# SBUF allocation order of the split operand tensors, and an extra zero matmul on the tensor engine at the head of the seven-product adjacency step

A Trainium2 kernel in raw Bass, reviewed for correctness before it was run.

## The reference

~~~python
import numpy as np
import jax
import jax.numpy as jnp
def _softmax(x, axis=-1):
    return jax.nn.softmax(x, axis=axis)
def _gelu(x):
    return jax.nn.gelu(x, approximate=True)
def _silu(x):
    return jax.nn.silu(x)
def _sigmoid(x):
    return jax.nn.sigmoid(x)
def _layernorm(x, axis=-1, eps=1e-05):
    m = jnp.mean(x, axis=axis, keepdims=True)
    v = jnp.var(x, axis=axis, keepdims=True)
    return (x - m) / jnp.sqrt(v + eps)
def _scatter_add(tgt, idx, src, axis=0):
    return tgt.at[idx].add(src)
def _segment_sum(src, seg, n):
    return jax.ops.segment_sum(src, seg, n)
kernel_name = 'mk_adj_resnorm_d2_adj_r2_34768e'
def setup_inputs(seed: int=0):
    np.random.seed(seed)
    _w = jnp.asarray
    def _rec_inputs():
        import jax
        import jax.numpy as jnp
        _gk = jax.random.key(seed)
        x = -0.0003929 + 0.9999 * jax.random.normal(jax.random.fold_in(_gk, 1), (16, 512, 256), jnp.float32)
        _w = (1.0 + jnp.arange(512, dtype=jnp.float32)) ** (-0.5)
        _w = _w / _w.mean()
        _pij = jnp.clip(0.00390625 * _w[:, None] * _w[None, :], 0.0, 1.0)
        _a = jax.random.uniform(jax.random.fold_in(_gk, 2), (16, 512, 512)) < _pij
        _a = jnp.logical_or(_a, jnp.eye(512, dtype=bool))
        _af = _a.astype(jnp.float32)
        _af = _af * jax.random.uniform(jax.random.fold_in(_gk, 3), (16, 512, 512), jnp.float32, 0.05, 1)
        adj = _af
        return (x, adj)
    x, adj = _rec_inputs()
    def _L0_gnn_setup():
        import jax, jax.numpy as jnp
        import numpy as np
        B, N, C_IN, C_OUT = (8, 2048, 256, 256)
        key = jax.random.key(seed)
        k1, k2, k3, k4 = jax.random.split(key, 4)
        node_features = jax.random.normal(k1, (B, N, C_IN), dtype=jnp.float32)
        adj_matrix = jax.random.uniform(k2, (B, N, N), dtype=jnp.float32)
        W = jax.random.normal(k3, (C_IN, C_OUT), dtype=jnp.float32) / np.sqrt(C_IN)
        b = jax.random.normal(k4, (C_OUT,), dtype=jnp.float32) * 0.01
        return {'node_features': node_features, 'adj_matrix': adj_matrix, 'W': W, 'b': b}
    _L0_gnn_all = _L0_gnn_setup()
    _L0_gnn_in = {k: v for k, v in _L0_gnn_all.items() if k in ('W', 'b')}
    del _L0_gnn_all
    def _L1_gnn_setup():
        import jax, jax.numpy as jnp
        import numpy as np
        B, N, F_IN, F_HID, F_OUT = (32, 512, 256, 256, 256)
        def _gcn_layer(x, adj, W, b):
            support = jnp.einsum('bnf,fh->bnh', x, W)
            return jnp.einsum('bnm,bmh->bnh', adj, support) + b
        key = jax.random.key(seed)
        ks = jax.random.split(key, 8)
        def xavier(k, fan_in, fan_out):
            bound = float(np.sqrt(6.0 / (fan_in + fan_out)))
            return jax.random.uniform(k, (fan_in, fan_out), jnp.float32, -bound, bound)
        return {'batch_graph': jax.random.normal(ks[0], (B, N, F_IN), jnp.float32), 'adj': jax.random.uniform(ks[1], (B, N, N), jnp.float32), 'W1': xavier(ks[2], F_IN, F_HID), 'b1': jnp.zeros((F_HID,), jnp.float32), 'W2': xavier(ks[3], F_HID, F_HID), 'b2': jnp.zeros((F_HID,), jnp.float32), 'W3': xavier(ks[4], F_HID, F_OUT), 'b3': jnp.zeros((F_OUT,), jnp.float32)}
    _L1_gnn_all = _L1_gnn_setup()
    _L1_gnn_in = {k: v for k, v in _L1_gnn_all.items() if k in ('W1', 'b1', 'W2', 'b2', 'W3', 'b3')}
    del _L1_gnn_all
    return {'x': x, 'adj': adj, 'L0_gnn_W': _L0_gnn_in['W'], 'L0_gnn_b': _L0_gnn_in['b'], 'L1_gnn_W1': _L1_gnn_in['W1'], 'L1_gnn_b1': _L1_gnn_in['b1'], 'L1_gnn_W2': _L1_gnn_in['W2'], 'L1_gnn_b2': _L1_gnn_in['b2'], 'L1_gnn_W3': _L1_gnn_in['W3'], 'L1_gnn_b3': _L1_gnn_in['b3']}
def reference(x, adj, L0_gnn_W, L0_gnn_b, L1_gnn_W1, L1_gnn_b1, L1_gnn_W2, L1_gnn_b2, L1_gnn_W3, L1_gnn_b3):
    import jax
    import jax.numpy as jnp
    def _L0_gnn_ref(node_features, adj_matrix, W, b):
        import jax, jax.numpy as jnp
        import numpy as np
        B, N, C_IN, C_OUT = (8, 2048, 256, 256)
        num_neighbours = adj_matrix.sum(axis=-1, keepdims=True)
        h = jnp.einsum('bni,io->bno', node_features, W) + b
        h = jnp.einsum('bnm,bmo->bno', adj_matrix, h)
        return h / num_neighbours
    def _L1_gnn_ref(batch_graph, adj, W1, b1, W2, b2, W3, b3):
        import jax, jax.numpy as jnp
        import numpy as np
        B, N, F_IN, F_HID, F_OUT = (32, 512, 256, 256, 256)
        def _gcn_layer(x, adj, W, b):
            support = jnp.einsum('bnf,fh->bnh', x, W)
            return jnp.einsum('bnm,bmh->bnh', adj, support) + b
        x = jax.nn.relu(_gcn_layer(batch_graph, adj, W1, b1))
        x = jax.nn.relu(_gcn_layer(x, adj, W2, b2))
        out = _gcn_layer(x, adj, W3, b3)
        return out
    x = _layernorm(x + _L0_gnn_ref(x, adj, L0_gnn_W, L0_gnn_b), axis=-1)
    x = _layernorm(x + _L1_gnn_ref(x, adj, L1_gnn_W1, L1_gnn_b1, L1_gnn_W2, L1_gnn_b2, L1_gnn_W3, L1_gnn_b3), axis=-1)
    return x
_drawn_inputs = setup_inputs
def setup_inputs(seed=0):
    import zlib
    import numpy as np
    out = dict(_drawn_inputs(seed))
    spreads = {'L1_gnn_b1': (0.0, 0.1), 'L1_gnn_b2': (0.0, 0.1), 'L1_gnn_b3': (0.0, 0.1)}
    factors = {'L0_gnn_b': 4.781}
    for name, (base, spread) in spreads.items():
        noise = np.random.default_rng([zlib.crc32(name.encode()), seed]).standard_normal(out[name].shape)
        drawn = base * np.exp(spread * noise) if base else spread * noise
        out[name] = jnp.asarray(drawn.astype(out[name].dtype))
    for name, factor in factors.items():
        out[name] = (out[name] * factor).astype(out[name].dtype)
    return out
~~~

## The kernel before

This version passed the check below.

Parts that the change does not touch are left out, as marked.

~~~python
from contextlib import ExitStack
import concourse.bass as bass
from concourse import mybir
ALU = mybir.AluOpType
ACT = mybir.ActivationFunctionType
F32 = mybir.dt.float32
F32R = mybir.dt.float32r
P = 128
RING = 3
DMA = 16
EPS = 1e-5
ONES = 2
H_ROW = 320
WARM = 18
def build(nc, xT, x, adjT, adj, w0, w123, b03, b12, out):
    NB = x.shape[0]
    T = x.shape[2]
    F = x.shape[3]
    KF = F // P
    N = T * P
    TURNS = (NB - 1) // RING
    assert NB == TURNS * RING + 1
    with ExitStack() as ctx:
        def sb(name, shape, dt):
            return ctx.enter_context(nc.sbuf_tensor(name, shape, dt))
        def sem(name):
            return ctx.enter_context(nc.semaphore(name))
        xT_raw = sb("xT_raw", [P, T, F], F32)
        x_raw = sb("x_raw", [P, T, F], F32)
        adj_raw = sb("adj_raw", [P, T, N], F32)
        adj_rows = sb("adj_rows", [P, T, N], F32)
        w_raw = sb("w_raw", [P, 4, KF, F], F32)
        b03_all = sb("b03_all", [P, 2 * F], F32)
        b0_all, b3_all = b03_all[:, 0:F], b03_all[:, F:2 * F]
        b12_col = sb("b12_col", [P, 16], F32)
        b1_col, b2_col = b12_col[:, 0:KF], b12_col[:, KF:2 * KF]
        zeros = sb("zeros", [P, F], F32R)
        eps_col = sb("eps_col", [P, 1], F32)
        sqrt_eps = sb("sqrt_eps", [P, 1], F32)
        def pair(name, shape):
            return sb(name + "_hi", shape, F32R), sb(name + "_lo", shape, F32R)
        w_both = sb("w_both", [P, 4, KF, 2, F], F32R)
        w_hi, w_lo = w_both[:, :, :, 0, :], w_both[:, :, :, 1, :]
        adj_hi, adj_lo = pair("adj", [P, RING, T, N])
        x1_hi, x1_lo = pair("x1", [P, T, F])
        s2_hi, s2_lo = pair("s2", [P, T, F])
        S_hi, S_lo = pair("S", [P, 4, 2, P])
        inv_rows = sb("inv_rows", [P, T], F32)
        std1 = sb("std1", [P, T], F32)
        xT_hi, xT_lo = pair("xT", [P, T, F])
        T_hi, T_lo = pair("T", [P, 4, 2, N // 2])
        x2_hi, x2_lo = pair("x2", [P, KF, N])
        x3_hi, x3_lo = x2_hi, x2_lo
        s3_hi, s3_lo = pair("s3", [P, T, F])
        h_hi, h_lo = pair("h", [P, T, H_ROW])
        h_half = sb("h_half", [P, F], F32)
        s3_half = sb("s3_half", [P, F], F32)
        xb = sb("xb", [P, T, F], F32)
        v1 = sb("v1", [P, T, F], F32)
        x1 = sb("x1", [P, T, F], F32)
        x1b = sb("x1b", [P, RING, T, F], F32)
        v2 = sb("v2", [P, T, F], F32)
        S_raw = sb("S_raw", [P, 4, 2, P], F32)
        rows = sb("rows", [P, T], F32)
        stats1 = sb("stats1", [P, T, 6], F32)
        stats2 = sb("stats2", [P, T, 6], F32)
        moments1 = sb("moments1", [P, T, 2], F32)
        moments2 = sb("moments2", [P, T, 2], F32)
        std2 = sb("std2", [P, T], F32)
        rstd1 = sb("rstd1", [P, T], F32)
        shift1 = sb("shift1", [P, T], F32)
        rstd2 = sb("rstd2", [P, T], F32)
        bank_b = [ctx.enter_context(nc.psum_tensor(f"bank_b{j}", [P, 512], F32)) for j in range(T)]
        bank_a = [ctx.enter_context(nc.psum_tensor(f"bank_a{j}", [P, 512], F32)) for j in range(T)]
        w0_loaded = sem("w0_loaded")
        w123_loaded = sem("w123_loaded")
        b03_loaded = sem("b03_loaded")
        b12_loaded = sem("b12_loaded")
        xT1_loaded = sem("xT1_loaded")
        xT_loaded = sem("xT_loaded")
        x_loaded = sem("x_loaded")
        adj_loaded = [sem(f"adj_half{n}_loaded") for n in range(2)]
        adj1_loaded = [sem(f"adj1_half{n}_loaded") for n in range(2)]
        adj_tile_split = [[sem(f"adj{i}_tile{k}_split") for k in range(T)] for i in range(2)]
        x1_tile_split = [sem(f"x1_tile{k}_split") for k in range(T)]
        shift1_ready = sem("shift1_ready")
        x1_loaded = sem("x1_loaded")
        rows_loaded = sem("rows_loaded")
        rows_ready = sem("rows_ready")
        inv_rows_ready = sem("inv_rows_ready")
        stored = sem("stored")
        eps_set = sem("eps_set")
        zeros_set = sem("zeros_set")
        ones_set = sem("ones_set")
        w_hi_ready = sem("w_hi_ready")
        w123_split = [sem(f"w{n}_split") for n in range(1, 4)]
        w0_hi_ready = sem("w0_hi_ready")
        w0_split = sem("w0_split")
        xT_hi_ready = sem("xT_hi_ready")
        xT_split = sem("xT_split")
        adj_hi_ready = sem("adj_hi_ready")
        adj_split = sem("adj_split")
        xb_ready = sem("xb_ready")
        p0_done = sem("p0_done")
        p1_done = sem("p1_done")
        p2_done = sem("p2_done")
        m1_done, m2_done, m6_done, m5_done, m3_done = [sem(f"m{i}_done") for i in (1, 2, 6, 5, 3)]
        m1_copied = sem("m1_copied")
        c11_added = sem("c11_added")
        w_ready = sem("w_ready")
        u_ready = sem("u_ready")
        v_ready = sem("v_ready")
        c2_added = sem("c2_added")
        c12_added = sem("c12_added")
        S_ready = sem("S_ready")
        S_hi_ready = sem("S_hi_ready")
        S_split = sem("S_split")
        T_ready = sem("T_ready")
        T_hi_ready = sem("T_hi_ready")
        T_split = sem("T_split")
        p3_done = sem("p3_done")
        p4_done = sem("p4_done")
        p5_done = sem("p5_done")
        p6_done = sem("p6_done")
        p7_done = sem("p7_done")
        h_joined = sem("h_joined")
        s3_joined = sem("s3_joined")
        h_second_half = sem("h_second_half")
        s3_second_half = sem("s3_second_half")
        h_hi_ready = sem("h_hi_ready")
        h_split = sem("h_split")
        inv_ready = sem("inv_ready")
        v1_ready = sem("v1_ready")
        stats1_ready = sem("stats1_ready")
        moments1_ready = sem("moments1_ready")
        std1_ready = sem("std1_ready")
        rstd1_ready = sem("rstd1_ready")
        x1_ready = sem("x1_ready")
        x1b_ready = sem("x1b_ready")
        x1_hi_ready = sem("x1_hi_ready")
        x1_split = sem("x1_split")
        g_hi_ready = sem("g_hi_ready")
        g_split = sem("g_split")
        x2_hi_ready = sem("x2_hi_ready")
        x2_split = sem("x2_split")
        s2_hi_ready = sem("s2_hi_ready")
        s2_split = sem("s2_split")
        x3_hi_ready = sem("x3_hi_ready")
        x3_split = sem("x3_split")
        s3_hi_ready = sem("s3_hi_ready")
        s3_split = sem("s3_split")
        v2_ready = sem("v2_ready")
        stats2_ready = sem("stats2_ready")
        moments2_ready = sem("moments2_ready")
        std2_ready = sem("std2_ready")
        rstd2_ready = sem("rstd2_ready")
        y_ready = sem("y_ready")
        def at(batch, per, n):
            turn, r = batch
            return turn * (RING * per) + (r * per + n)
        def v2_of(batch):
            return v1 if batch is LAST else v2
        def before(batch, n=1):
            return batch[0], batch[1] - n
        def slot(batch):
            return batch[1] % RING
        FIRST, LAST = (0, 0), (TURNS - 1, RING)
        second = before(FIRST, -1)
        def three_passes(pe, acc, st, mv, start, stop):
            pe.matmul(acc, st[0], mv[0], start=start, stop=False)
            pe.matmul(acc, st[0], mv[1], start=False, stop=False)
            return pe.matmul(acc, st[1], mv[0], start=False, stop=stop)
        adj1_raw = adj_rows
        xT1_raw, x1_raw = v2, S_raw.rearrange("p a b c -> p a (b c)")
        T_raw = w_raw
        S3, S1, S2, S4 = range(4)
# ... lines 177 to 185 left out
        m2, m3, m4, m7 = c11, c12, c21, c22
        m6, m5, m1 = [bank_b[j][:, right] for j in range(1, T)]
        m1_copy, u, v, w = [xb[:, j, :] for j in range(T)]
        def bank_g(batch):
            return bank_b[0:2] if batch is FIRST else bank_a[2:4]
        def bank_x2(batch):
            return bank_b[2:4] if batch is FIRST else bank_a[0:2]
        def bank_s2(batch):
            return bank_b if batch is FIRST else bank_a
        def bank_v1(batch):
            return bank_a if batch is second else bank_b
        s3_last_hi, s3_last_lo = h_hi[:, :, 0:F], h_lo[:, :, 0:F]
        block = ctx.enter_context(nc.Block())
# ... lines 199 to 224 left out
                for k in range(half * T // 2, (half + 1) * T // 2):
                    sp.wait_ge(adj_tile_split[0][k], 1)
            def third_rows_free():
                for k in range(T):
                    sp.wait_ge(adj_tile_split[1][k], 1)
            load(2, third_adj_free, third_rows_free)
            with sp.Fori(3, NB) as i:
                load(i, lambda half: sp.wait_ge(T_ready, (i - 2) * 4),
                     lambda: sp.wait_ge(rows_ready, i * T))
                sp.wait_ge(y_ready, (i - 2) * T)
                sp.dma_start(out[i - 3], v2[:, :, :]).then_inc(stored, DMA)
            for b in (NB - 3, NB - 2):
                sp.wait_ge(y_ready, (b + 1) * T)
                sp.dma_start(out[b], v2[:, :, :]).then_inc(stored, DMA)
            for j in range(T):
                sp.wait_ge(y_ready, (NB - 1) * T + j + 1)
                sp.dma_start(out[NB - 1, :, j, :], v2_of(LAST)[:, j, :]).then_inc(stored, DMA)
            sp.wait_ge(stored, (1 + NB - 1 + T) * DMA)
        @block.tensor
        def _(pe):
            def xw_product(done, bank, st, n, ready, side_by_side=False):
                for j in range(T):
                    ready(j)
                    for k in range(KF):
                        hi, lo = st[0](k, j), st[1](k, j)
                        mv = w_hi[:, n, k, :], w_lo[:, n, k, :]
                        if side_by_side and j == 0 and k == 0:
                            pe.matmul(bank[j][:, 0:2 * F], hi, w_both[:, n, k, :, :], start=True, stop=False)
                            mm = pe.matmul(bank[j][:, 0:F], lo, mv[0], start=False, stop=False)
                        else:
                            mm = three_passes(pe, bank[j][:, 0:F], (hi, lo), mv, k == 0, k == KF - 1)
                    mm.then_inc(done, 1)
            def columns(t):
                return lambda k, j: t[:, k, j * P:(j + 1) * P]
            def features(t):
                return lambda k, j: t[:, j, k * P:(k + 1) * P]
            def p0(nxt, reader, read, banks=bank_b):
                def ready(j):
                    if j % (T // 2) == 0:
                        pe.wait_ge(xT_split, at(nxt, 2, j // (T // 2) + 1))
                    if reader is not None:
                        pe.wait_ge(reader, at(read, T, j + 1))
                xw_product(p0_done, banks, (features(xT_hi), features(xT_lo)), 0, ready,
                           side_by_side=reader is not None)
            def warm_up():
                pe.wait_ge(zeros_set, 1)
                for _ in range(WARM):
                    pe.matmul(bank_a[T - 1][:, 0:F], zeros[:, 0:P], zeros[:, :], start=True, stop=True)
            def p0_first():
                for j in range(T):
                    half = j // (T // 2)
                    pe.wait_ge(xT_hi_ready, half + 1)
                    for k in range(KF):
                        pe.matmul(bank_b[j][:, 0:F], features(xT_hi)(k, j), w_hi[:, 0, k, :], start=k == 0, stop=False)
                    pe.wait_ge(w0_split, 1)
                    for k in range(KF):
                        pe.matmul(bank_b[j][:, 0:F], features(xT_hi)(k, j), w_lo[:, 0, k, :], start=False, stop=False)
                    pe.wait_ge(xT_split, half + 1)
                    for k in range(KF):
                        mm = pe.matmul(bank_b[j][:, 0:F], features(xT_lo)(k, j), w_hi[:, 0, k, :],
                                       start=False, stop=k == KF - 1)
                    mm.then_inc(p0_done, 1)
            def p1_first(tiles):
                for k in range(T):
                    pe.wait_ge(h_split, max(k + 1, len(tiles)))
                    pe.wait_ge(adj_tile_split[0][k], 1)
                    for j in tiles:
                        cols = slice(j * P, (j + 1) * P)
                        mm = three_passes(pe, bank_b[j][:, 0:F + ONES],
                                          (adj_hi[:, 0, k, cols], adj_lo[:, 0, k, cols]),
                                          (h_hi[:, k, 0:F + ONES], h_lo[:, k, 0:F + ONES]), k == 0, k == T - 1)
                        if k == T - 1:
                            mm.then_inc(p1_done, 1)
            def p2_first(tiles):
                for k in tiles:
                    pe.wait_ge(x1_tile_split[k], 1)
                    for f in range(KF):
                        cols = slice(f * P, (f + 1) * P)
                        mm = three_passes(pe, bank_g(FIRST)[f][:, :], (x1_hi[:, k, cols], x1_lo[:, k, cols]),
                                          (adj_hi[:, 0, k, :], adj_lo[:, 0, k, :]), k == 0, k == T - 1)
                        if k == T - 1:
                            mm.then_inc(p2_done, 1)
            def p1(new, tiles=range(T)):
                if new is not second:
                    pe.wait_ge(h_split, at(new, T, T))
                    pe.wait_ge(adj_split, at(new, T, -T))
                s = slot(new)
                width = F + ONES if new is second else F
                for j in tiles:
                    cols = slice(j * P, (j + 1) * P)
                    for k in range(T):
                        if new is second and j == 0:
                            pe.wait_ge(h_split, at(new, T, k + 1))
                            pe.wait_ge(adj_tile_split[1][k], 1)
                        mm = three_passes(pe, bank_v1(new)[j][:, 0:width],
                                          (adj_hi[:, s, k, cols], adj_lo[:, s, k, cols]),
                                          (h_hi[:, k, 0:width], h_lo[:, k, 0:width]), k == 0, k == T - 1)
                    mm.then_inc(p1_done, 1)
            def adj_product_T(batch, done, banks, st, split):
                s = slot(batch)
                for f in range(KF):
                    cols = slice(f * P, (f + 1) * P)
                    for k in range(T):
                        if f == 0:
                            pe.wait_ge(split, at(batch, T, k + 1))
                        mm = three_passes(pe, banks[f][:, :], (st[0][:, k, cols], st[1][:, k, cols]),
                                          (adj_hi[:, s, k, :], adj_lo[:, s, k, :]), k == 0, k == T - 1)
                    mm.then_inc(done, 1)
            def p2(new):
                adj_product_T(new, p2_done, bank_a[2:4], (x1_hi, x1_lo), x1_split)
            def p2_by_seven(new):
                s = slot(new)
                low, high = range(0, 2), range(2, 4)
                def x1_block(f, tiles):
                    cols = slice(f * P, (f + 1) * P)
                    return [(x1_hi[:, k, cols], x1_lo[:, k, cols]) for k in tiles]
                def S_block(i):
                    return [(S_hi[:, i, k, :], S_lo[:, i, k, :]) for k in range(2)]
                def adj_block(tiles, side):
                    return [(adj_hi[:, s, k, side], adj_lo[:, s, k, side]) for k in tiles]
                def T_block(i):
                    return [(T_hi[:, i, k, :], T_lo[:, i, k, :]) for k in range(2)]
                def product(acc, st, mv):
                    three_passes(pe, acc, st[0], mv[0], True, False)
                    return three_passes(pe, acc, st[1], mv[1], False, True)
                pe.wait_ge(x1_split, at(new, T, 2))
                product(m1, x1_block(0, low), adj_block(low, left)).then_inc(m1_done, 1)
                pe.wait_ge(x1_split, at(new, T, T))
                product(m2, x1_block(0, high), adj_block(high, left)).then_inc(m2_done, 1)
                pe.wait_ge(T_split, at(new, 4, 4 - 8))
                pe.wait_ge(S_split, at(new, 4, 1 - 8))
                product(m7, S_block(S3), T_block(T3))
                product(m4, x1_block(1, high), T_block(T4))
                pe.wait_ge(S_split, at(new, 4, 2 - 8))
                product(m6, S_block(S2), T_block(T2)).then_inc(m6_done, 1)
                pe.wait_ge(S_split, at(new, 4, 3 - 8))
                pe.wait_ge(c11_added, at(new, 1, -1))
                product(m3, S_block(S4), adj_block(high, right)).then_inc(m3_done, 1)
                pe.wait_ge(S_split, at(new, 4, 4 - 8))
                product(m5, S_block(S1), T_block(T1)).then_inc(m5_done, 1)
            def p3(new, by_seven=False):
                g_hi, g_lo = g_of(new)
                order = (1, 0) if by_seven else (0, 1)
                for side in (left, right):
                    for n, k in enumerate(order):
                        if side is left:
                            pe.wait_ge(g_split, at(new, KF, n + 1))
                        for f in range(KF):
                            cols = slice(f * P, (f + 1) * P)
                            mm = three_passes(pe, bank_x2(new)[f][:, side],
                                              (w_hi[:, 1, k, cols], w_lo[:, 1, k, cols]),
                                              (g_hi[:, k, side], g_lo[:, k, side]), n == 0, n == KF - 1)
                            if side is right and n == KF - 1:
                                mm.then_inc(p3_done, 1)
            def p4(old):
                pe.wait_ge(x2_split, at(old, KF, KF))
                xw_product(p4_done, bank_s2(old), (columns(x2_hi), columns(x2_lo)), 2, lambda j: None)
            def p5(old):
                adj_product_T(old, p5_done, bank_a[0:2], (s2_hi, s2_lo), s2_split)
            def p6(old, reader, read, by_seven):
                def ready(j):
                    pe.wait_ge(reader, at(read, T, j + 1))
                    if by_seven and j > 0:
                        pe.wait_ge((u_ready, v_ready, m1_copied)[j - 1], at(read, 1, -1))
                pe.wait_ge(x3_split, at(old, KF, KF))
                xw_product(p6_done, bank_b, (columns(x3_hi), columns(x3_lo)), 3, ready, side_by_side=True)
            def p6_last(old):
                for k in range(KF):
                    pe.wait_ge(x3_split, at(LAST, KF, k + 1))
                    for j in range(T):
                        cols = slice(j * P, (j + 1) * P)
                        if k == 0 and j < T // 2:
                            pe.wait_ge(v2_ready, at(old, T, j + 1))
                        mm = three_passes(pe, bank_b[j][:, 0:F], (x3_hi[:, k, cols], x3_lo[:, k, cols]),
                                          (w_hi[:, 3, k, :], w_lo[:, 3, k, :]), k == 0, k == KF - 1)
                        if k == KF - 1:
                            mm.then_inc(p6_done, 1)
            def p7(old, tiles=range(T), banks=bank_b):
                pe.wait_ge(s3_split, at(old, T, T))
                hi, lo = (s3_last_hi, s3_last_lo) if old is LAST else (s3_hi, s3_lo)
                s = slot(old)
                for j in tiles:
                    cols = slice(j * P, (j + 1) * P)
                    for k in range(T):
                        mm = three_passes(pe, banks[j][:, 0:F],
                                          (adj_hi[:, s, k, cols], adj_lo[:, s, k, cols]),
                                          (hi[:, k, :], lo[:, k, :]), k == 0, k == T - 1)
                    mm.then_inc(p7_done, 1)
            def step(new, by_seven=True):
                old, nxt = before(new), before(new, -1)
                p5(old)
                if by_seven:
                    p2_by_seven(new)
                else:
                    p2(new)
                p6(old, v1_ready, new, by_seven)
                p3(new, by_seven)
                p7(old)
                p0(nxt, v2_ready, old)
                p4(new)
                p1(nxt)
            warm_up()
            pe.wait_ge(w0_hi_ready, 1)
            p0_first()
            pe.wait_ge(ones_set, 2 * T)
            p1_first(range(0, T // 2))
            for j in range(T // 2, T):
                p1_first(range(j, j + 1))
            p0(second, None, None, bank_a)
            p2_first(range(0, T))
            p1(second, range(0, 1))
            pe.wait_ge(w123_split[0], 1)
            p3(FIRST)
            p1(second, range(1, 3))
            pe.wait_ge(w123_split[1], 1)
            p4(FIRST)
            p1(second, range(3, T))
            pe.wait_ge(w123_split[2], 1)
            for r in range(1, RING + 1):
                step((0, r), by_seven=r > 1)
            with pe.Fori(1, TURNS - 1) as turn:
                for r in range(1, RING + 1):
                    step((turn, r))
            for r in range(1, RING):
                step((TURNS - 1, r))
            old = before(LAST)
            p5(old)
            p2_by_seven(LAST)
            p6(old, v1_ready, LAST, True)
            p3(LAST, True)
            p7(old, range(0, 2))
            p4(LAST)
            p5(LAST)
            p7(old, range(2, 3), bank_a)
            p6_last(old)
            p7(old, range(3, T), bank_a)
            p7(LAST)
        @block.scalar
        def _(act):
            def copy_hi(dst, src):
                return act.activation(dst, src, ACT.Copy)
            def split_w(n):
                act.wait_ge(w123_loaded, DMA)
                copy_hi(w_hi[:, n, :, :], w_raw[:, n, :, :]).then_inc(w_hi_ready, 1)
            def split_xT(nxt, half):
                tiles = slice(half * T // 2, (half + 1) * T // 2)
                if nxt is second:
                    act.wait_ge(xT1_loaded, DMA)
                elif nxt is FIRST:
                    act.wait_ge(xT_loaded, DMA)
                else:
# ... lines 476 to 490 left out
            def row_sum(nxt, j):
                if j == 0:
                    act.wait_ge(rows_loaded, at(nxt, DMA, -DMA))
                act.activation(adj_rows[:, j, :], adj_rows[:, j, :], ACT.Copy,
                               accum_out=rows[:, j:j + 1]).then_inc(rows_ready, 1)
            def h(new, banks=bank_b, tiles=range(T)):
                for j in tiles:
                    if j == 0 and new is not FIRST and new is not second:
# ... lines 499 to 508 left out
            def s3_halved(old):
                act.wait_ge(p6_done, at(old, T, 1))
                act.activation(s3_half[:, :], bank_b[0][:, F:2 * F], ACT.Copy).then_inc(s3_second_half, 1)
            def s3(old):
                hi = s3_last_hi if old is LAST else s3_hi
                for j in range(T):
                    if j == 0 and old is not LAST:
                        act.wait_ge(s3_joined, at(old, 1, 1))
                    else:
                        act.wait_ge(p6_done, at(old, T, j + 1))
                    copy_hi(hi[:, j, :], bank_b[j][:, 0:F]).then_inc(s3_hi_ready, 1)
            def std_1(new, j):
                act.wait_ge(moments1_ready, at(new, T, j + 1))
                act.activation(std1[:, j:j + 1], moments1[:, j, 1:2], ACT.Sqrt,
                               bias=eps_col[:, :]).then_inc(std1_ready, 1)
            def x1_split_hi(new, j):
                act.wait_ge(x1_ready, at(new, T, j + 1))
                copy_hi(x1_hi[:, j, :], x1[:, j, :]).then_inc(x1_hi_ready, 1)
            def normalize_first(j):
                act.wait_ge(shift1_ready, j + 1)
                act.activation(x1[:, j, :], v1[:, j, :], ACT.Identity, bias=shift1[:, j:j + 1],
                               scale=rstd1[:, j:j + 1]).then_inc(x1_ready, 1)
                act.activation(x1_hi[:, j, :], v1[:, j, :], ACT.Identity, bias=shift1[:, j:j + 1],
                               scale=rstd1[:, j:j + 1]).then_inc(x1_hi_ready, 1)
            def split_S(new, i):
                act.wait_ge(S_ready, at(new, 4, i + 1 - 8))
                copy_hi(S_hi[:, i, :, :], S_raw[:, i, :, :]).then_inc(S_hi_ready, 1)
            def split_T(nxt, i):
                act.wait_ge(T_ready, at(nxt, 4, i + 1 - 8))
                copy_hi(T_hi[:, i, :, :], T_raw[:, i, :, :]).then_inc(T_hi_ready, 1)
            def norm1(new, ahead, turns=range(T + 1)):
                for j in turns:
# ... lines 541 to 587 left out
            def norm2(old, tiles=range(T)):
                for j in tiles:
                    act.wait_ge(moments2_ready, at(old, T, j + 1))
                    act.activation(std2[:, j:j + 1], moments2[:, j, 1:2], ACT.Sqrt,
                                   bias=eps_col[:, :]).then_inc(std2_ready, 1)
            def step(new, last=False, ahead=True, by_seven=True):
                old, nxt = before(new), before(new, -1)
                x3(old, 0)
# ... lines 596 to 696 left out
        def _(dve):
# ... lines 698 to 707 left out
            def split_x1_tile(j):
                dve.wait_ge(x1_hi_ready, j + 1)
                dve.wait_ge(x1_ready, j + 1)
                sub_hi(x1_lo[:, j, :], x1[:, j, :], x1_hi[:, j, :]).then_inc(x1_tile_split[j], 1)
            def split_w(n):
                dve.wait_ge(w_hi_ready, n)
                sub_hi(w_lo[:, n, :, :], w_raw[:, n, :, :], w_hi[:, n, :, :]).then_inc(w123_split[n - 1], 1)
            def join(bank, half):
                return dve.tensor_tensor(bank[:, 0:F], bank[:, 0:F], half[:, :], ALU.add)
            def h(new, banks=bank_b, tiles=range(T)):
                if new is not FIRST and new is not second:
                    dve.wait_ge(h_second_half, at(new, 1, -1))
# ... lines 720 to 727 left out
            def s3(old):
                hi, lo = (s3_last_hi, s3_last_lo) if old is LAST else (s3_hi, s3_lo)
                if old is not LAST:
                    dve.wait_ge(s3_second_half, at(old, 1, 1))
                    join(bank_b[0], s3_half).then_inc(s3_joined, 1)
                for j in range(T):
                    dve.wait_ge(s3_hi_ready, at(old, T, j + 1))
                    sub_hi(lo[:, j, :], bank_b[j][:, 0:F], hi[:, j, :]).then_inc(s3_split, 1)
            def norm1_early(new, turns=range(T + 2)):
                for j in turns:
# ... lines 738 to 745 left out
                    if 0 <= b < T:
# ... lines 747 to 752 left out
                        else:
                            dve.wait_ge(x1b_ready, at(new, T, b + 1 - T))
                            dve.tensor_scalar(x1[:, b, :], v1[:, b, :], moments1[:, b, 0:1], rstd1[:, b:b + 1],
                                              ALU.subtract, ALU.mult).then_inc(x1_ready, 1)
                    if a < T:
                        dve.wait_ge(v1_ready, at(new, T, a + 1))
                        dve.bn_stats(stats1[:, a, :], v1[:, a, :]).then_inc(stats1_ready, 1)
                    if 0 <= c < T and new is not FIRST:
                        dve.wait_ge(x1_hi_ready, at(new, T, c + 1))
                        sub_hi(x1_lo[:, c, :], x1[:, c, :], x1_hi[:, c, :]).then_inc(x1_split, 1)
                    if a < T:
                        dve.wait_ge(eps_set, 1)
                        dve.wait_ge(stats1_ready, at(new, T, a + 1))
                        dve.bn_aggr(moments1[:, a, :], stats1[:, a, :]).then_inc(moments1_ready, 1)
            def sum_S(new, i):
                left, right = slice(0, P), slice(P, F)
                low, high = slice(0, 2), slice(2, 4)
                if i == S3:
                    dve.wait_ge(x1_ready, at(new, T, 2))
                    a, b, op = x1[:, low, left], x1[:, low, right], ALU.subtract
                elif i == S1:
                    dve.wait_ge(x1_ready, at(new, T, T))
                    a, b, op = x1[:, low, right], x1[:, high, right], ALU.add
                elif i == S2:
                    dve.wait_ge(S_ready, at(new, 4, S1 + 1 - 8))
                    a, b, op = S_raw[:, S1, :, :], x1[:, low, left], ALU.subtract
                else:
                    dve.wait_ge(S_ready, at(new, 4, S2 + 1 - 8))
                    a, b, op = x1[:, high, left], S_raw[:, S2, :, :], ALU.subtract
                dve.tensor_tensor(S_raw[:, i, :, :], a, b, op).then_inc(S_ready, 1)
            def split_S(new, i):
                dve.wait_ge(S_hi_ready, at(new, 4, i + 1 - 8))
                sub_hi(S_lo[:, i, :, :], S_raw[:, i, :, :], S_hi[:, i, :, :]).then_inc(S_split, 1)
            def add_c11(new):
                dve.wait_ge(m1_copied, at(new, 1, -1))
# ... lines 788 to 807 left out
            def norm1(new, first_sums=False):
                for j in range(T + 2):
# ... lines 810 to 830 left out
                    if 0 <= b < T:
                        dve.wait_ge(x1b_ready, at(new, T, b + 1 - T))
                        dve.wait_ge(rstd1_ready, at(new, T, b + 1))
                        dve.tensor_scalar(x1[:, b, :], v1[:, b, :], moments1[:, b, 0:1], rstd1[:, b:b + 1],
                                          ALU.subtract, ALU.mult).then_inc(x1_ready, 1)
                    if a < T:
                        dve.wait_ge(v1_ready, at(new, T, a + 1))
                        dve.bn_stats(stats1[:, a, :], v1[:, a, :]).then_inc(stats1_ready, 1)
                    if 0 <= c < T:
                        dve.wait_ge(x1_hi_ready, at(new, T, c + 1))
                        sub_hi(x1_lo[:, c, :], x1[:, c, :], x1_hi[:, c, :]).then_inc(x1_split, 1)
                    if a < T:
                        dve.wait_ge(eps_set, 1)
# ... lines 844 to 852 left out
            def x3(old, f):
                dve.wait_ge(x3_hi_ready, at(old, KF, f + 1))
                sub_hi(x3_lo[:, f, :], bank_a[f][:, :], x3_hi[:, f, :]).then_inc(x3_split, 1)
            def sum_v2(old, a, banks=bank_b):
                if a == 0:
                    dve.wait_ge(x1b_ready, at(old, T, T))
# ... lines 859 to 873 left out
            def y(old, b):
                dve.wait_ge(rstd2_ready, at(old, T, b + 1))
                dve.tensor_scalar(v2_of(old)[:, b, :], v2_of(old)[:, b, :], moments2[:, b, 0:1], rstd2[:, b:b + 1],
                                  ALU.subtract, ALU.mult).then_inc(y_ready, 1)
            def norm2(old, turns=range(T + 1), banks=bank_b):
                for j in turns:
                    a, b = j, j - 1
# ... lines 881 to 898 left out
            def norm2_rest(old):
                for b in range(2, T):
                    rstd_2(old, b)
                    y(old, b)
            def step(new, last=False, by_seven=True):
                old, nxt = before(new), before(new, -1)
                if by_seven:
# ... lines 906 to 930 left out
                if not last:
# ... lines 932 to 935 left out
                    norm1(nxt, first_sums=not by_seven)
            dve.memset(zeros[:, :].bitcast(F32), 0.0).then_inc(zeros_set, 1)
            dve.memset(eps_col[:, :], EPS).then_inc(eps_set, 1)
            for j in range(T):
# ... lines 940 to 987 left out
        def _(pool):
# ... lines 989 to 1000 left out
            def add_b3(batch, tiles=range(T)):
                for j in tiles:
                    pool.wait_ge(x1_ready, at(batch, T, j + 1))
                    pool.tensor_tensor(x1b[:, slot(batch), j, :], x1[:, j, :], b3_all[:, :],
                                       ALU.add).then_inc(x1b_ready, 1)
            def split_w(n):
# ... lines 1007 to 1014 left out
            def split_x1_tile(j):
                pool.wait_ge(x1_hi_ready, j + 1)
                pool.wait_ge(x1_ready, j + 1)
                pool.tensor_tensor(x1_lo[:, j, :], x1[:, j, :], x1_hi[:, j, :].bitcast(F32),
                                   ALU.subtract).then_inc(x1_tile_split[j], 1)
            def split_xT1():
# ... lines 1021 to 1051 left out
            def split_T(nxt):
                for i in range(4):
                    pool.wait_ge(T_hi_ready, at(nxt, 4, i + 1 - 8))
                    pool.tensor_tensor(T_lo[:, i, :, :], T_raw[:, i, :, :], T_hi[:, i, :, :].bitcast(F32),
                                       ALU.subtract).then_inc(T_split, 1)
            def step(new, by_seven=True):
                nxt = before(new, -1)
                if by_seven:
# ... lines 1060 to 1101 left out
def kernel(**inputs):
# ... lines 1103 to 1107 left out
    NB, N, F = x.shape
    T, KF = N // P, F // P
# ... lines 1110 to 1119 left out
    arrays["b03"] = np.tile(np.concatenate([np.asarray(inputs["L0_gnn_b"]), np.asarray(inputs["L1_gnn_b3"])]), (P, 1))
# ... lines 1121 to 1124 left out
    args = [nc.dram_tensor(k, a.shape, mybir.dt.from_np(a.dtype), kind="ExternalInput").ap()
            for k, a in arrays.items()]
    y = nc.dram_tensor("out_y", (NB, P, T, F), F32, kind="ExternalOutput").ap()
# ... lines 1128 to 1131 left out
~~~

## The change

The change regroups the SBUF tensors so that `T_hi/T_lo` follow `s2`, and `x1_hi/x1_lo` and `S_hi/S_lo` follow `xT`, without changing any shape. It also issues one small matmul of zeros at the start of `p2_by_seven`. That matmul keeps the tensor engine active before it waits for the normalized features. Its result goes to the last 64 columns of the area that `m1` overwrites next, so the arithmetic is meant to stay the same.

~~~diff
--- before.py
+++ after.py
@@ -41,15 +41,15 @@
             return sb(name + "_hi", shape, F32R), sb(name + "_lo", shape, F32R)
         w_both = sb("w_both", [P, 4, KF, 2, F], F32R)
         w_hi, w_lo = w_both[:, :, :, 0, :], w_both[:, :, :, 1, :]
         adj_hi, adj_lo = pair("adj", [P, RING, T, N])
-        x1_hi, x1_lo = pair("x1", [P, T, F])
         s2_hi, s2_lo = pair("s2", [P, T, F])
-        S_hi, S_lo = pair("S", [P, 4, 2, P])
+        T_hi, T_lo = pair("T", [P, 4, 2, N // 2])
         inv_rows = sb("inv_rows", [P, T], F32)
         std1 = sb("std1", [P, T], F32)
         xT_hi, xT_lo = pair("xT", [P, T, F])
-        T_hi, T_lo = pair("T", [P, 4, 2, N // 2])
+        x1_hi, x1_lo = pair("x1", [P, T, F])
+        S_hi, S_lo = pair("S", [P, 4, 2, P])
         x2_hi, x2_lo = pair("x2", [P, KF, N])
         x3_hi, x3_lo = x2_hi, x2_lo
         s3_hi, s3_lo = pair("s3", [P, T, F])
         h_hi, h_lo = pair("h", [P, T, H_ROW])
@@ -346,8 +346,9 @@
                     return [(T_hi[:, i, k, :], T_lo[:, i, k, :]) for k in range(2)]
                 def product(acc, st, mv):
                     three_passes(pe, acc, st[0], mv[0], True, False)
                     return three_passes(pe, acc, st[1], mv[1], False, True)
+                pe.matmul(bank_b[T - 1][:, N - 64:N], zeros[:, 0:P], zeros[:, 0:64], start=True, stop=True)
                 pe.wait_ge(x1_split, at(new, T, 2))
                 product(m1, x1_block(0, low), adj_block(low, left)).then_inc(m1_done, 1)
                 pe.wait_ge(x1_split, at(new, T, T))
                 product(m2, x1_block(0, high), adj_block(high, left)).then_inc(m2_done, 1)
~~~

## The check

The check is the build for the chip, then a run in the instruction-level simulator with its race detector on. The run must end, and the outputs must be finite and agree with the reference within bounds. The ways it can end:

A. it passes
B. a data race: two accesses to the same memory (SBUF, PSUM or DRAM) that nothing orders, a PSUM bank conflict among them
C. a semaphore race: a wait that different increments can meet, or an increment or clear that is not ordered with a wait and can change what the wait sees
D. deadlock or hang: instructions wait on each other for ever, whether the build finds the cycle, the simulator stops, or the run times out
E. NaN or inf turns up in an output or on the way
F. wrong values: finite, but they differ from the reference by more than the check allows
G. a read of memory that was never written or still holds another tile's data, or an access out of bounds
H. the build refuses the kernel: no space, an operand or instruction that the hardware rules do not allow, or a check of the builder such as low-precision accumulation
I. the chip stops the program with an error

## The review, before the run

**Allocation order.** The moved tensors keep their shapes and dtypes: `x1` 4 KiB each, `S` 4 KiB each, `T` 8 KiB each. By the listed shapes the total is about 207.4 KiB per partition both before and after. The small tensors `inv_rows` and `std1` still sit between multiples of 1 KiB, so padding does not change. No visible code relies on two tensors being neighbours. Safe.

**Operands of the new matmul.** `zeros[:, 0:P]` and `zeros[:, 0:64]` are F32R, as in `warm_up`. The memset is ordered by `pe.wait_ge(zeros_set, 1)` at the start of the PE program, and no visible line writes `zeros` again. The output `bank_b[T - 1][:, N - 64:N]` is columns 448 to 511 of `bank_b[3]`, inside one bank. Safe.

**Values.** `m1` is `bank_b[3][:, right]`, columns 256 to 511. Its `product` starts with `start=True`, so the zeros are overwritten. The new `start=True` clears written-bits over the whole of `bank_b[3]`. PE has no open accumulation there: `p1(new)` has been issued in full, and `p6` starts its own groups. Numerics are unchanged.

**Earlier readers of columns 256 to 511.** The previous `m1` is copied out and signalled by `m1_copied`. `p6` of the previous step waits for it at j = 3. For the first step by seven, `(0, 2)`, the earlier user is `bank_x2(FIRST)`, closed by the `x2_split` wait in `p4(FIRST)`. At byte level this half is ordered.

**Readers of the other half of the bank.** This is the place to trust least.
- The previous step ends with `p1(nxt)`, which writes `bank_b[j][:, 0:F]` for the batch now called `new`. The vector engine's `norm1` reads those four banks to make `v1` and signals `v1_ready`.
- PE then runs `p5(old)`, which waits only on `s2_split` of `old`. Those increments belong to the product `p4`, issued before `p1`. They should come before `norm1(new)` in the vector program, so they say nothing about the read of `bank_b[3]`.
- The first wait that covers this read is `pe.wait_ge(x1_split, at(new, T, 2))`. In `norm1`, the second `x1_split` is at c = 1, so j = 3 and a = 3. In that iteration `dve.wait_ge(v1_ready, at(new, T, a + 1))` and `bn_stats` come first. Hence `x1_split` at 2 implies `v1_ready` at 4, and `m1` was safe in `bank_b[3]`.
- The new matmul stands before that wait. No semaphore orders its write to `bank_b[3]` with the vector read of `bank_b[3][:, 0:F]`. The explicit `v1_ready` waits come only later, in `p6`.

The columns are disjoint, 0 to 255 against 448 to 511, but PSUM conflicts go by bank and quadrant. The Trainium skill's PSUM page says a TensorE write and a VectorE access at disjoint columns of one bank and quadrant still collide, and tells authors to guard by bank.

The kernel follows that rule elsewhere. `m3` waits for `c11_added`, which appears to guard the other half of its own bank. `p6` waits for `(u_ready, v_ready, m1_copied)[j - 1]` before writing the left halves beside `m6`, `m5` and `m1`.

**Timing.** `p5` is 24 matmuls of 512 columns, roughly 5 µs warm. The `v1` read of tile 3 probably finishes during it, so the two accesses may not overlap in simulated time. A detector that works from ordering reports the pair anyway. One that compares only bytes or only times would let it pass.

**Trips.** The pair occurs at every call: steps `(0, 2)` and `(0, 3)`, each loop trip, the tail steps and `LAST`. The first chance is step `(0, 2)`, because its `bank_v1` is `bank_b`.

**Semaphores and progress.** The new instruction neither waits nor increments, so all counts are unchanged. No deadlock and no new semaphore race.

Chances: A 0.31, B 0.62, C 0.01, D 0.01, E 0.01, F 0.01, G 0.01, H 0.01, I 0.01.

Forecast: B

## The result

The version failed with a data race.

~~~text
PsumBankConflict: PSUM bank conflict (core 0): DVE READ(bank_b3) and the earlier PE WRITE(bank_b3) both use PSUM bank 3, partitions 0-31, and nothing orders them: the earlier instruction is PE instruction #497 and engine DVE is only synchronized with PE instructions through #472. Two engines may not access one 2048-byte PSUM bank within the same 32-partition quadrant at the same time, reads included and whether or not their bytes overlap (here partitions 0-127 on PE and 0-127 on DVE): the bank is one single-ported RAM per partition and the hardware does not arbitrate. On trn2 the NEFF runs to completion and NRT reports TRAINIUM_NC_ERROR_TYPE_PSUM_COLLISION (NRT_EXEC_COMPLETED_WITH_ERR, code 1004), a colliding read can return corrupted data and a colliding Activation or DVE write is mostly dropped; measured for every pairing of a PE write, an Activation read or write and a DVE read or write in one block, clean across quadrants and across banks. Order the two with a semaphore wait, or put them on different banks. (neuron-cc's scheduler fences such pairs, in a pass concourse does not run; Tile serializes the accesses to each PSUM bank.)
Prior Instruction I-720 :  PE Matmult out=[dt.float32@bank_b3_set+448:[[512, 128], [1, 64]]] in=[dt.float32r@zeros_set:[[256, 128], [1, 64]], dt.float32r@zeros_set:[[256, 128], [1, 128]]] start_tensor_calc=True stop_tensor_calc=True tile_size=(128, 128) tile_position=(0, 0) 
Current Instruction I-4545 : DVE TensorScalarPtr wait:S[xb_ready]>=12 out=[dt.float32@v1_set+768:[[1024, 128], [1, 256]]] in=[dt.float32@bank_b3_set:[[512, 128], [1, 256]], dt.float32@inv_rows_set+3:[[4, 128], [1, 1]], dt.float32@xb_set+768:[[1024, 128], [1, 256]]] op0=AluOpType.mult reverse0=False op1=AluOpType.add reverse1=False apply_transpose=False is_tensor_scalar_addr=False is_scalar_tensor_tensor=True is_tensor_tensor_scan=False negate_second_output=False  update:S[v1_ready]++1
~~~

## The repair

A later version passed the same check. Against the failing version:

~~~diff
--- before.py
+++ after.py
@@ -341,20 +341,20 @@
                 def S_block(i):
                     return [(S_hi[:, i, k, :], S_lo[:, i, k, :]) for k in range(2)]
                 def adj_block(tiles, side):
                     return [(adj_hi[:, s, k, side], adj_lo[:, s, k, side]) for k in tiles]
                 def T_block(i):
                     return [(T_hi[:, i, k, :], T_lo[:, i, k, :]) for k in range(2)]
                 def product(acc, st, mv):
                     three_passes(pe, acc, st[0], mv[0], True, False)
                     return three_passes(pe, acc, st[1], mv[1], False, True)
+                pe.wait_ge(x1_split, at(new, T, 2))
                 pe.matmul(bank_b[T - 1][:, N - 64:N], zeros[:, 0:P], zeros[:, 0:64], start=True, stop=True)
-                pe.wait_ge(x1_split, at(new, T, 2))
                 product(m1, x1_block(0, low), adj_block(low, left)).then_inc(m1_done, 1)
                 pe.wait_ge(x1_split, at(new, T, T))
                 product(m2, x1_block(0, high), adj_block(high, left)).then_inc(m2_done, 1)
                 pe.wait_ge(T_split, at(new, 4, 4 - 8))
                 pe.wait_ge(S_split, at(new, 4, 1 - 8))
                 product(m7, S_block(S3), T_block(T3))
                 product(m4, x1_block(1, high), T_block(T4))
                 pe.wait_ge(S_split, at(new, 4, 2 - 8))
                 product(m6, S_block(S2), T_block(T2)).then_inc(m6_done, 1)
~~~

## Why

**The fault.** The added line `pe.matmul(bank_b[T - 1][:, N - 64:N], zeros[:, 0:P], zeros[:, 0:64], start=True, stop=True)` writes `bank_b[3]` before any wait that covers the vector engine's read of that bank. The read takes columns 0 to 255 and the write takes columns 448 to 511. No byte is shared, but both use PSUM bank 3 in the same quadrants.

**Counting to the message.** Each `three_passes` call is three matmuls, with T = 4 and KF = 2. The PE program begins:

- `warm_up` 18, `p0_first` 24, both halves of `p1_first` 48: total 90.
- `p0(second, ...)` 24, `p2_first` 24: total 138.
- `p1(second)` in three parts 48, `p3(FIRST)` 24, `p4(FIRST)` 24: total 234.
- Step (0, 1): `p5` 24, `p2` 24, `p6` 23, `p3` 24, `p7` 48, `p0` 23, `p4` 24, `p1` 48: total 472. `p6` and `p0` lose one matmul each to `side_by_side`.

PE #472 is therefore the last matmul of `p1` for batch (0, 2), which increments `p1_done`. Step (0, 2) then issues the 24 matmuls of `p5(old)`, #473 to #496. The zero matmul is #497. Both numbers are the ones in the message: DVE is "only synchronized with PE instructions through #472", and the conflicting write is "PE instruction #497".

The DVE side agrees. I-4545 reads `bank_b3` columns 0 to 255, writes `v1` at offset 768, which is tile 3, and waits for `xb_ready` at 12. With one increment per tile, 12 is `at((0, 2), 4, 4)`. It is the read that turns the result of `p1` for batch (0, 2) into `v1`.

DVE follows #472, so it reads a finished product. Nothing makes #497 wait for that read. Between #472 and #497, PE waits only inside `p5(old)`, on `s2_split`, and that did not order the read before #497.

**The repair.** It moves `pe.wait_ge(x1_split, at(new, T, 2))` above the zero matmul and changes nothing else. In `norm1`, the turn with a = 3 runs `dve.wait_ge(v1_ready, at(new, T, a + 1))` ahead of the `x1_split` increment of tile c. With c two turns behind a, that increment is the second one. I-4545 is the instruction that makes the fourth `v1_ready` increment of batch (0, 2). PE therefore passes the wait only after tile 3 has been read. The lines that define a, b and c in `norm1` are left out. `range(T + 2)` and the passing run support that spacing.

This is a cure, because the write is really ordered after the read. It also means that the matmul no longer fills the time before that wait. `m1` overwrites its columns either way, so deleting it should serve as well (not run with the new allocation order).

**Unrelated lines.** The reordered SBUF tensors stay as they are in the repaired version, which passes.

**Not settled.** The run reports one pair and stops there. By the code, the same pair arises at every later call of `p2_by_seven`, but no run shows those.

## On a chip

The Trainium skill's PSUM page reports that a TensorE write and a VectorE read of one bank and quadrant at the same time raise `PSUM_COLLISION` (status 1004), disjoint columns included, and that colliding reads mostly return wrong data. Such a read could corrupt `v1` for tile 3. Whether the two would overlap in time on a chip is not shown.

## The review in hindsight

The review was right on the letter, the bank, the two column ranges and the first step concerned.

The deciding step was to look past the bytes that the matmul overwrites to the other half of the bank: "No semaphore orders its write to `bank_b[3]` with the vector read of `bank_b[3][:, 0:F]`." It reached this by asking what each PE wait between `p1` and the new line implies, and found that the first wait to cover the read stood just below the matmul. The repair moves exactly that wait.

One guess found no support in the run. The review wrote that "The v1 read of tile 3 probably finishes during it", that is, during `p5`. The tool took the PE write as the earlier access and the DVE read as the current one, so the run does not bear the guess out. The review did not rest the forecast on it, since it said that a detector working from ordering reports the pair anyway.

## What to carry to other kernels

When an instruction is added that writes PSUM, list every other engine's access to the whole bank and quadrant, including columns that the new write does not touch. Then find the wait that orders each one. A matmul whose result is thrown away still occupies its bank. If it is placed above an existing wait, it does not get the orderings that this wait alone gives to the instructions below it.
